# A change to a kernel

A Trainium2 kernel in Tile for eight cores. Each change is traced through the code before it is run; then its result is given, and at the end why.

## The inputs

From the reference program:

~~~python
kernel_name = 'mk_adj_preln_d1_adj_r2_568cc6'
_drawn_inputs = setup_float32
def setup_float32(seed: int=0):
    np.random.seed(seed)
    _w = jnp.asarray
    def _rec_inputs():
        import jax
        import jax.numpy as jnp
        _gk = jax.random.key(0)
        x = 7.22e-05 + 1 * jax.random.normal(jax.random.fold_in(_gk, 1), (4096, 256), jnp.float32)
        _a = jax.random.bernoulli(jax.random.fold_in(_gk, 2), 0.000488281, (4096, 4096))
        _a = jnp.logical_or(_a, jnp.eye(4096, dtype=bool))
        _af = _a.astype(jnp.float32)
        _af = _af * jax.random.uniform(jax.random.fold_in(_gk, 3), (4096, 4096), jnp.float32, 0.05, 1)
        adj = _af
        return (x, adj)
    x, adj = _rec_inputs()
    def _L0_gnn_setup():
        import jax, jax.numpy as jnp
        import numpy as np
        N = 8192
        F_IN = 256
        F_OUT = 256
        key = jax.random.key(0)
        k = jax.random.split(key, 6)
        h = jax.random.normal(k[0], (N, F_IN), dtype=jnp.float32)
        adj = jax.random.uniform(k[1], (N, N), dtype=jnp.float32)
        W_neigh = jax.random.normal(k[2], (F_OUT, F_IN), dtype=jnp.float32) * (1.0 / np.sqrt(F_IN))
        b_neigh = jax.random.normal(k[3], (F_OUT,), dtype=jnp.float32) * 0.01
        W_self = jax.random.normal(k[4], (F_OUT, F_IN), dtype=jnp.float32) * (1.0 / np.sqrt(F_IN))
        b_self = jax.random.normal(k[5], (F_OUT,), dtype=jnp.float32) * 0.01
        return {'h': h, 'adj': adj, 'W_neigh': W_neigh, 'b_neigh': b_neigh, 'W_self': W_self, 'b_self': b_self}
    _L0_gnn_all = _L0_gnn_setup()
    _L0_gnn_in = {k: v for k, v in _L0_gnn_all.items() if k in ('W_neigh', 'b_neigh', 'W_self', 'b_self')}
    del _L0_gnn_all
    return {'x': x, 'adj': adj, 'L0_gnn_W_neigh': _L0_gnn_in['W_neigh'], 'L0_gnn_b_neigh': _L0_gnn_in['b_neigh'], 'L0_gnn_W_self': _L0_gnn_in['W_self'], 'L0_gnn_b_self': _L0_gnn_in['b_self']}
def setup_float32(seed=0):
    import zlib
    import numpy as np
    out = dict(_drawn_inputs(seed))
    spreads = {}
    factors = {'L0_gnn_b_neigh': 8.0, 'L0_gnn_b_self': 8.0}
    for name, (base, spread) in spreads.items():
        noise = np.random.default_rng([zlib.crc32(name.encode()), seed]).standard_normal(out[name].shape)
        drawn = base * np.exp(spread * noise) if base else spread * noise
        out[name] = jnp.asarray(drawn.astype(out[name].dtype))
    for name, factor in factors.items():
        out[name] = (out[name] * factor).astype(out[name].dtype)
    return out
def setup_inputs():
    return {k: jnp.asarray(v).astype(jnp.bfloat16) for k, v in setup_float32(0).items()}
~~~

## The kernel

This version passes the check below.

~~~python
import concourse.bass as bass
import concourse.tile as tile
from concourse import mybir
from concourse.libnrt import PhysicalAddress, get_dma_mask_from_physical, logical_to_physical_core_id
from concourse.masks import make_identity
BF = mybir.dt.bfloat16
F32 = mybir.dt.float32
I32 = mybir.dt.int32
ALU = mybir.AluOpType
ACTF = mybir.ActivationFunctionType
ENG = mybir.EngineType
NR = 8
ND = 4
F = 256
RPC = 512
NB = RPC // 128
GW = 258
PW = 258
SYNC = mybir.DependencyInfo(mybir.DependencyClass.Sync, mybir.DependencyReason.DATA)
def input_shard_spec():
    return {"x": (("core_a", "core_b", "hbm"), None), "adj": (None, "core_a")}
def phys_of(arm, rank):
    base = arm.logical - arm.logical % NR
    return logical_to_physical_core_id(base + rank, arm.node_id_4 & 1, trn_type="TRN2")
def kernel(tc, ins, outs):
    nc = tc.nc
    x, adj = ins["x"], ins["adj"]
    wn, bn = ins["L0_gnn_W_neigh"], ins["L0_gnn_b_neigh"]
    ws, bs = ins["L0_gnn_W_self"], ins["L0_gnn_b_self"]
    out = outs[0]
    with (
        tc.sbuf_pool(name="const", bufs=1) as cp,
        tc.sbuf_pool(name="work", bufs=2) as wp,
        tc.psum_pool(name="pacc", bufs=4) as pacc,
        tc.psum_pool(name="pt", bufs=2) as ptp,
        tc.psum_pool(name="pm", bufs=2) as pmp,
        tc.manual_schedule(engines={ENG.PE, ENG.Activation, ENG.DVE, ENG.Pool, ENG.SP}),
    ):
        xk = cp.tile([128, NB, F], BF, name="xk")
        xv = x.rearrange("(I m e) f -> I m (e f)", I=2, e=2)
        wnat = [cp.tile([128, 2, F], BF, name=f"wnat{w}") for w in range(2)]
        nc.sync.dma_start(out=xk[:, 0], in_=xv[0, :, 0:F])
        nc.scalar.dma_start(out=wnat[0][:], in_=wn.rearrange("(b p) f -> p b f", p=128))
        nc.sync.dma_start(out=xk[:, 1], in_=xv[0, :, F:2 * F])
        A = [[[cp.tile([128, 8, cols], BF, name=f"A{h}{I}{c}") for c in range(RPC // cols)] for I in range(2)]
             for h, cols in enumerate((RPC // 2, RPC))]
        for arm in tc.SwitchCoreId([ENG.SP]):
            rank = arm.logical % NR
            for h in range(2):
                for I in range(2):
                    row = (rank if h else (rank + ND) % NR) * RPC + 256 * I
                    for c, a in enumerate(A[h][I]):
                        cols = a.shape[2]
                        for p in range(ND):
                            col = p * RPC + c * cols
                            nc.sync.dma_start(out=a[32 * p:32 * p + 32], in_=adj[row:row + 256, col:col + cols].rearrange("(r g) k -> r g k", g=8))
        warm = cp.tile([128, 512], BF, name="warm")
        nc.vector.memset(warm[:], 0.0)
        idb = cp.tile([128, 128], BF, name="idb")
        make_identity(nc, idb[:])
        nc.gpsimd.dma_start(out=xk[:, 2:4].rearrange("p e f -> p (e f)"), in_=xv[1])
        b2 = cp.tile([128, 2, F], BF, name="b2")
        GO = cp.tile([128, NB, GW], BF, name="GO")
        nc.gpsimd.memset(GO[:, :, F:GW], 1.0)
        nc.gpsimd.dma_start(out=wnat[1][:], in_=ws.rearrange("(b p) f -> p b f", p=128))
        nc.gpsimd.dma_start(out=b2[:, 0], in_=bn.rearrange("(o f) -> o f", o=1).broadcast_to([128, F]))
        nc.gpsimd.dma_start(out=b2[:, 1], in_=bs.rearrange("(o f) -> o f", o=1).broadcast_to([128, F]))
        PS = [cp.tile([128, PW], BF, name=f"PS{j}") for j in range(NB)]
        deg = cp.tile([128, NB], F32, name="deg")
        tiny = cp.tile([128, 1], F32, name="tiny")
        epst = cp.tile([128, 1], F32, name="epst")
        nc.vector.memset(epst[:], 1e-5)
        nc.scalar.activation(tiny[:], epst[:], ACTF.Sqrt)
        pwarm = pacc.tile([128, 512], F32, name="pwarm", tag="acc")
        def keep_warm(n, cols=512):
            for _ in range(n):
                nc.tensor.matmul(pwarm[:, 0:cols], lhsT=warm[:, 0:128], rhs=warm[:, 0:cols], start=True, stop=True)
        keep_warm(5)
        stats = cp.tile([128, NB, 6], F32, name="stats")
        mv = cp.tile([128, NB, 2], F32, name="mv")
        rstd = cp.tile([128, NB], F32, name="rstd")
        h = cp.tile([128, NB, F], BF, name="h")
        def stat(i):
            nc.vector.bn_stats(out=stats[:, i], in_=xk[:, i])
        def aggregate(i):
            nc.vector.bn_aggr(out=mv[:, i], in_=stats[:, i])
        def center(i):
            nc.vector.tensor_scalar(out=h[:, i], in0=xk[:, i], scalar1=mv[:, i, 0:1], scalar2=0.0, op0=ALU.subtract, op1=ALU.max)
        def deviation(i):
            nc.scalar.activation(rstd[:, i:i + 1], mv[:, i, 1:2], ACTF.Sqrt, bias=epst[:], scale=1.0)
        def reciprocal_std(i):
            nc.vector.reciprocal(rstd[:, i:i + 1], rstd[:, i:i + 1])
        wT = [cp.tile([128, 2, F], BF, name=f"wT{w}") for w in range(2)]
        def w_transpose(w):
            for fh in range(2):
                pw = pacc.tile([128, F], BF, name="pw", tag="acc")
                for ob in range(2):
                    nc.tensor.transpose(pw[:, ob * 128:(ob + 1) * 128], wnat[w][:, ob, fh * 128:(fh + 1) * 128], idb[:])
                nc.scalar.copy(wT[w][:, fh], pw[:])
        hT = cp.tile([128, 2, NB, 128], BF, name="hT")
        def h_transpose(i, evac=nc.scalar.copy):
            ph = ptp.tile([128, 2, 128], BF, name="ph", tag="t")
            for fh in range(2):
                nc.tensor.transpose(ph[:, fh], h[:, i, fh * 128:(fh + 1) * 128], idb[:])
            evac(hT[:, :, i], ph[:])
        def project(i, w, dst, pool=pmp, tag="m"):
            pg = pool.tile([128, F], F32, name="pg", tag=tag)
            for fh in range(2):
                nc.tensor.matmul(pg[:], lhsT=hT[:, fh, i], rhs=wT[w][:, fh], start=(fh == 0), stop=(fh == 1))
            nc.scalar.activation(dst, pg[:], ACTF.Copy, scale=rstd[:, i:i + 1])
        GM = [cp.tile([128, 4, GW], BF, name=f"GM{i}") for i in range(NB)]
        PT = [cp.tile([128, PW], BF, name=f"PT{j}") for j in range(NB)]
        OB = [[cp.tile([128, NR // n, F], BF, name=f"OB{j}{D}") for D in range(n)] for j, n in enumerate((1, 1, 1, 2))]
        with tc.collective(replica_groups=[list(range(NR))], shared_outs=[o[:] for o in GM + PT + sum(OB, [])], sems=NB + 2 + NB + 1 + 1) as cc:
            arrived_g, arrived_pt = cc.sems[0:NB], cc.sems[NB:NB + 2]
            arrived_ob = [cc.sems[6:7], cc.sems[7:8], cc.sems[8:9], cc.sems[9:11]]
            sent = cc.sems[11]
            def send_g(i):
                for arm in tc.SwitchCoreId([ENG.Pool]):
                    rank = arm.logical % NR
                    P = rank % ND
                    there = [PhysicalAddress.from_phys(phys_of(arm, rank - P + q)) for q in range(ND)]
                    def piece(u):
                        return ([GO[32 * u:32 * u + 32, i]],
                                [bass.Dst(GM[i][32 * P:32 * P + 32, u], rid=pa.rid, pnc=pa.pnc, write_sem=arrived_g[i].sem) for pa in there])
                    cc.remote_dma_fused([bass.RemoteDMATransfer(dma_engine_mask=0xFFFF, pieces=[piece(u) for u in range(4)])], local_sem=sent)
            AT = [[cp.tile([128, 8, 128], I32, name=f"AT{h}{i}") for i in range(NB)] for h in range(2)]
            def transpose_adj(h, i, I):
                parts = A[h][i // 2]
                src = parts[I if len(parts) == 2 else 0][:].bitcast(I32).rearrange("p (g e) (w c) -> p e w g c", e=2, c=32)[:, i % 2]
                if len(parts) == 1:
                    src = src[:, 4 * I:4 * I + 4]
                nc.vector.transpose(AT[h][i][:, 4 * I:4 * I + 4].rearrange("p w (r g) -> p w g r", g=4), src)
            selft = cp.tile([128, NB, F], F32, name="selft")
            def project_self(i):
                project(i, 1, selft[:, i], *((pmp, "m") if i >= 2 else (pacc, "acc")))
            stat(0)
            aggregate(0)
            deviation(0)
            center(0)
            w_transpose(0)
            stat(1)
            aggregate(1)
            h_transpose(0, nc.vector.tensor_copy)
            keep_warm(3, 128)
            reciprocal_std(0)
            center(1)
            deviation(1)
            project(0, 0, GO[:, 0, 0:F])
            send_g(0)
            stat(2)
            aggregate(2)
            h_transpose(1, nc.vector.tensor_copy)
            w_transpose(1)
            center(2)
            reciprocal_std(1)
            project(1, 0, GO[:, 1, 0:F])
            send_g(1)
            deviation(2)
            stat(3)
            h_transpose(2, nc.vector.tensor_copy)
            aggregate(3)
            center(3)
            reciprocal_std(2)
            project_self(0)
            project(2, 0, GO[:, 2, 0:F])
            send_g(2)
            transpose_adj(0, 0, 0)
            h_transpose(3)
            deviation(3)
            project_self(1)
            project_self(2)
            transpose_adj(0, 1, 0)
            reciprocal_std(3)
            for j, I in ((0, 1), (1, 1), (2, 0), (3, 0), (2, 1), (3, 1)):
                transpose_adj(0, j, I)
            for i in range(NB):
                cc.wait_inc(arrived_g[i], 64, acquire=[GM[i][:]])
            def mm(acc, h, j, i, first, last, cols=(0, GW - 1)):
                for u in range(4):
                    lw = AT[h][j][:, 4 * (i // 2) + u].bitcast(BF).rearrange("p (r e) -> p r e", e=2)[:, :, i % 2]
                    nc.tensor.matmul(acc[:], lhsT=lw, rhs=GM[i][:, u, cols[0]:cols[1]], start=(first and u == 0), stop=(last and u == 3))
            def send_partial(j):
                for arm in tc.SwitchCoreId([ENG.Pool]):
                    rank = arm.logical % NR
                    p1 = phys_of(arm, rank ^ ND)
                    pa = PhysicalAddress.from_phys(p1)
                    cc.remote_dma(PT[j][:], PS[j][:], remote_sem=arrived_pt[j // 2], pid=pa.pnc, routing_id=pa.rid, dma_engine_mask=get_dma_mask_from_physical(arm.pa.phys, p1), local_sem=sent)
            def partial(j, acc):
                nc.scalar.copy(PS[j][:, 0:F], acc[:, 0:F])
                d, hi, lo = deg[:, j:j + 1], PS[j][:, F:F + 1], PS[j][:, F + 1:F + 2]
                nc.scalar.activation(d, acc[:, F:F + 1], ACTF.Identity, bias=epst[:], scale=1.0)
                nc.scalar.copy(hi, d)
                nc.scalar.activation(lo, hi, ACTF.Identity, bias=d, scale=-1.0)
                send_partial(j)
            acc = [pacc.tile([128, GW - 1], F32, name="acc", tag="acc") for _ in range(2)]
            for i in range(NB):
                for j in range(2):
                    mm(acc[j], 0, j, i, i == 0, i == NB - 1)
                    if i == 0 and j == 0:
                        project(3, 0, GO[:, 3, 0:F])
                        send_g(3)
                        bsum = cp.tile([128, F], F32, name="bsum")
                        xb = cp.tile([128, NB, F], F32, name="xb")
                        nc.gpsimd.tensor_tensor(out=bsum[:], in0=b2[:, 0], in1=b2[:, 1], op=ALU.add)
                        for b in range(NB):
                            nc.gpsimd.tensor_tensor(out=xb[:, b], in0=xk[:, b], in1=bsum[:], op=ALU.add)
                if i == 1:
                    project_self(3)
            partial(0, acc[0])
            partial(1, acc[1])
            acc = [pacc.tile([128, GW - 1], F32, name="acc", tag="acc") for _ in range(2)]
            for I in range(2):
                for j in range(2):
                    for i in (2 * I, 2 * I + 1):
                        mm(acc[j], 0, j + 2, i, i == 0, i == NB - 1)
                    if I == 1:
                        partial(j + 2, acc[j])
            for i in range(NB):
                nc.vector.tensor_tensor(out=selft[:, i], in0=selft[:, i], in1=xb[:, i], op=ALU.add)
            outv = out.rearrange("(r I m e) f -> I e m r f", r=NR, I=2, e=2)
            def divide(j, sums, recip, cols):
                t = wp.tile([128, F], BF, name="t")
                n = cols[1] - cols[0]
                c = slice(*cols)
                nc.vector.scalar_tensor_tensor(out=t[:, 0:n], in0=sums, scalar=recip, in1=selft[:, j, c], op0=ALU.mult, op1=ALU.add)
                nc.vector.tensor_tensor(out=OB[j][0][:, 0, c], in0=t[:, 0:n], in1=xk[:, j, c], op=ALU.max)
            def finish(j, a):
                rd = wp.tile([128, 1], F32, name="rd")
                num = wp.tile([128, F], F32, name="num")
                nc.vector.tensor_tensor(out=rd[:], in0=a[:, F:F + 1], in1=pdeg[:, j:j + 1], op=ALU.add)
                nc.vector.tensor_tensor(out=num[:], in0=a[:, 0:F], in1=PT[j][:, 0:F], op=ALU.add)
                nc.vector.reciprocal(rd[:], rd[:])
                divide(j, num[:], rd[:], (0, F))
                deliver(j)
            def deliver(j, last=False):
                n = len(OB[j])
                for arm in tc.SwitchCoreId([ENG.Pool, ENG.SP]):
                    rank = arm.logical % NR
                    p0 = phys_of(arm, 0)
                    if rank == 0:
                        for D in range(n):
                            group = range(NR // n * D, NR // n * (D + 1))
                            got = sum(get_dma_mask_from_physical(phys_of(arm, r), p0).bit_count() for r in group if r)
                            cc.wait_inc(arrived_ob[j][D], got, acquire=[OB[j][D][:]])
                            nc.sync.dma_start(out=outv[j // 2, j % 2, :, group.start:group.stop], in_=OB[j][D][:])
                    else:
                        pa = PhysicalAddress.from_phys(p0)
                        D, slot = divmod(rank, NR // n)
                        cc.remote_dma(OB[j][D][:, slot], OB[j][0][:, 0], remote_sem=arrived_ob[j][D], pid=pa.pnc, routing_id=pa.rid,
                                      dma_engine_mask=get_dma_mask_from_physical(arm.pa.phys, p0), local_sem=sent)
                    if last:
                        total = NB * 16 + NB * 8 + (NB * get_dma_mask_from_physical(arm.pa.phys, p0).bit_count() if rank else 0)
                        cc.wait_inc(sent, total, acquire_for_writing=[GO[:]] + [p[:] for p in PS] + [o[:] for o in sum(OB, [])], block_collective=True)
            for h in range(2):
                cc.wait_inc(arrived_pt[h], 16, acquire=[PT[2 * h][:], PT[2 * h + 1][:]])
            pdeg = cp.tile([128, NB], F32, name="pdeg")
            own = [pacc.tile([128, GW - 1], F32, name="acc", tag="acc") for j in range(NB)]
            for j, I in ((0, 0), (0, 1), (1, 0), (1, 1)):
                transpose_adj(1, j, I)
            for j in range(NB - 1):
                nc.gpsimd.tensor_tensor(out=pdeg[:, j:j + 1], in0=PT[j][:, F:F + 1], in1=PT[j][:, F + 1:F + 2], op=ALU.add)
            for j in range(NB - 1):
                for i in range(NB):
                    mm(own[j], 1, j, i, i == 0, i == NB - 1)
                finish(j, own[j])
                if j < 2:
                    for I in range(2):
                        transpose_adj(1, j + 2, I)
            j = NB - 1
            low, high = own[j], pmp.tile([128, F // 2 + 1], F32, name="high", tag="m")
            cut = F // 2
            nc.tensor.matmul(high[:], lhsT=idb[:], rhs=PT[j][:, cut:F + 1], start=True, stop=False)
            nc.tensor.matmul(high[:, F - cut:], lhsT=idb[:], rhs=PT[j][:, F + 1:F + 2], start=False, stop=False)
            for i in range(NB):
                mm(high, 1, j, i, False, i == NB - 1, (cut, F + 1))
            nc.tensor.matmul(low[:, 0:cut], lhsT=idb[:], rhs=PT[j][:, 0:cut], start=True, stop=False)
            for i in range(NB):
                mm(low[:, 0:cut], 1, j, i, False, i == NB - 1, (0, cut))
            rd = wp.tile([128, 1], F32, name="rd")
            nc.vector.reciprocal(rd[:], high[:, F - cut:])
            divide(j, high[:, 0:F - cut], rd[:], (cut, F))
            divide(j, low[:, 0:cut], rd[:], (0, cut))
            deliver(j, last=True)
~~~

## The check

Each version is built for the chip and then run in the instruction-level simulator with its race detector on. The run must end, and the outputs must be finite and agree with the reference within bounds. A version can fail by a data race, a semaphore race, a deadlock, NaN or inf, wrong values, a read of memory that it has not written, or a refusal by the build. The simulator fills memory that was never written with NaN and refuses most reads of bytes that still belong to an earlier tile. Tile gives a tile its slot at its first write; tiles of one tag take their slots in the order in which the code first writes them, while other ready work may be reordered; a deadlock over slots is found when the kernel is built.

## Change 1, to the kernel above

~~~diff
--- before.py
+++ after.py
@@ -225,13 +225,22 @@
                 c = slice(*cols)
                 nc.vector.scalar_tensor_tensor(out=t[:, 0:n], in0=sums, scalar=recip, in1=selft[:, j, c], op0=ALU.mult, op1=ALU.add)
                 nc.vector.tensor_tensor(out=OB[j][0][:, 0, c], in0=t[:, 0:n], in1=xk[:, j, c], op=ALU.max)
-            def finish(j, a):
+            def gather_sums(j, a):
                 rd = wp.tile([128, 1], F32, name="rd")
                 num = wp.tile([128, F], F32, name="num")
                 nc.vector.tensor_tensor(out=rd[:], in0=a[:, F:F + 1], in1=pdeg[:, j:j + 1], op=ALU.add)
                 nc.vector.tensor_tensor(out=num[:], in0=a[:, 0:F], in1=PT[j][:, 0:F], op=ALU.add)
                 nc.vector.reciprocal(rd[:], rd[:])
+                return num, rd
+            def finish(j, a):
+                num, rd = gather_sums(j, a)
                 divide(j, num[:], rd[:], (0, F))
+                deliver(j)
+            def finish_aside(j, a):
+                num, rd = gather_sums(j, a)
+                nc.scalar.activation(num[:], num[:], ACTF.Copy, scale=rd[:])
+                nc.gpsimd.tensor_tensor(out=num[:], in0=num[:], in1=selft[:, j], op=ALU.add)
+                nc.gpsimd.tensor_tensor(out=OB[j][0][:, 0], in0=num[:], in1=xk[:, j], op=ALU.max)
                 deliver(j)
             def deliver(j, last=False):
                 n = len(OB[j])
@@ -263,10 +272,14 @@
             for j in range(NB - 1):
                 for i in range(NB):
                     mm(own[j], 1, j, i, i == 0, i == NB - 1)
-                finish(j, own[j])
-                if j < 2:
-                    for I in range(2):
-                        transpose_adj(1, j + 2, I)
+                if j == 0:
+                    finish_aside(j, own[j])
+                    for b, I in ((2, 0), (2, 1), (3, 0)):
+                        transpose_adj(1, b, I)
+                else:
+                    finish(j, own[j])
+                if j == 1:
+                    transpose_adj(1, 3, 1)
             j = NB - 1
             low, high = own[j], pmp.tile([128, F // 2 + 1], F32, name="high", tag="m")
             cut = F // 2
~~~

### Trace

1. The diff, hunk by hunk.
 - Hunk 1 splits `finish` into `gather_sums` (DVE work: `rd`, `num`, reciprocal) plus `divide` and `deliver`.
 - It also adds `finish_aside`: one ScalarE `activation` in place on `num`, two `gpsimd.tensor_tensor` ops (the second into `OB[j][0][:, 0]`), then `deliver(j)`. The tags touched are `rd`, `num` and `t` of `wp` (bufs=2). No PSUM tile, semaphore or shape is added.
 - Hunk 2 calls `finish_aside` for j = 0 and `finish` for j = 1, 2. It moves `transpose_adj(1, 3, 0)` from after j = 1 to after j = 0, using a loop name `b`.

2. Names. `gather_sums` reads `pdeg`, a closure name bound by `pdeg = cp.tile(...)` before the first call. `finish_aside` calls `deliver`, defined below it but before any call runs. `gather_sums` returns `num, rd`, and both callers unpack in that order. The name `b` was earlier the loop variable of the `xb` adds; no function called afterwards reads a free `b`. These names hold.

3. Are all AT blocks written before they are read? Before the loop, (1,0,0), (1,0,1), (1,1,0) and (1,1,1) are transposed.
 - Trip j = 0: `mm(own[0], 1, 0, ...)` reads AT[1][0]. Afterwards DVE writes AT[1][2] words 0-3, AT[1][2] words 4-7, and AT[1][3] words 0-3.
 - Trip j = 1 reads AT[1][1]. After it, `transpose_adj(1, 3, 1)` fills AT[1][3] words 4-7.
 - Trip j = 2 reads AT[1][2], where `4 * (i // 2) + u` runs 0 to 7, all written after trip 0. Nothing is transposed after it.
 - The tail reads AT[1][3], complete after trip 1.
 Eight blocks are written once each, in the code ahead of their readers. Every AT is its own const tile, so moving one write earlier overwrites nothing.

4. The source of the moved transpose. For h = 1, cols = 512, so `A[1][i // 2]` has one part. With i = 3 it is `A[1][1][0]`, `[:, i % 2]` picks e = 1, and I = 0 takes words 0-3. That tile is filled by SP loads at the start of the code, and Tile orders the DVE read after them. The same operands are used as before, only sooner on DVE.

5. Operand legality of the new ScalarE op: `nc.scalar.activation(num[:], num[:], ACTF.Copy, scale=rd[:])`. `num` is [128,256] fp32 in SBUF and `rd` is [128,1] fp32 in SBUF. The Trainium skill's ScalarE page gives scale as an immediate or a per-partition pointer, applied before the function, so the result is num * rd. Input and output are the same elements at the same step, so there is no shifted overlap. Copy is one of the fillers present in every table set, so the earlier Sqrt creates no missing-function case.

6. Operand legality of the Pool ops. The first has `num` fp32 + `selft[:, 0]` fp32 into `num`, all SBUF [128,256]. The second takes the max of `num` fp32 and `xk[:, 0]` bf16 into a bf16 [128,256] slice of OB. Pool has no PSUM access, so does any operand reach PSUM? The only PSUM reads are `a[:, F:F + 1]` and `a[:, 0:F]`, and these stay on DVE in `gather_sums`, one PSUM input each. Max on this engine is named by the GPSIMD page's selection table as possible but slower. The fp32/bf16 mix is also within the elementwise fp32 path. No accumulation is done in bf16.

7. Is the arithmetic equal? Before: t = bf16(num * rd + selft), then max(t, xk) in bf16. Now: max(num * rd + selft, xk) rounded once to bf16. `rd` is reciprocal(a_deg + pdeg), unchanged. Since xk is already bf16 and rounding is monotone, rounding before or after the max gives the same choice apart from tiny fp32 differences. `selft[:, 0]` already includes xb from the DVE loop before the sums. Values agree.

8. Ordering of the chain on `num`: DVE writes `num` and `rd`; ACT reads both and rewrites `num`; Pool reads and rewrites `num`; Pool reads `num` again. Could the second Pool op start before the first has landed? Each Q7 core serves its own 16 partitions, and both ops start at partition 0, so no core reads another's lines. Tile also tracks the RAW and generates the semaphore wherever one is needed. The ACT and DVE handoffs are cross-engine dependencies that Tile emits from the tile accesses.

9. Pool write of OB against the send. On ranks 1 to 7, `deliver(0)` issues `cc.remote_dma(OB[0][0][:, slot], OB[0][0][:, 0], ...)` from the Pool queue, right behind the Pool op that writes the source. Issue order alone would not protect it: a DMA engine reads memory independently of the Q7 cores. The source is a declared tile operand, however, so the DMA carries a RAW dependency on the max op's completion. Tile keeps the semaphore for this tracked dependency.

10. Rank 0: `cc.wait_inc(arrived_ob[0][0], got, acquire=[OB[0][0][:]])` and then `nc.sync.dma_start` reads slots 0-7. Slot 0 is the local write, now by Pool. The SP store reads the whole tile, so it depends on that Pool write as well as on the acquire. Remote ranks write slots 1 to 7 (divmod(rank, 8) gives D = 0, slot = rank). Those bytes are disjoint from slot 0, so changing the local writer creates no overlap.

11. Slots in `wp`. `num`: j = 0 first slot, j = 1 second, j = 2 the first again. The j = 2 write on DVE waits for the last reader of num0, now the Pool max. `rd`: j = 0, 1, 2 and the tail's rd, where j = 2 reuses rd0's slot after the ACT read. `t`: now only j = 1, 2 and twice for j = 3, one fewer tile than before.

12. Can those waits close a cycle? Pool's max for j = 0 needs ACT's scale, DVE's j = 0 sums and selft. ACT's earlier work ends with `partial(3, ...)`, which needs only first-half matmuls. On Pool, ahead of the max, stand the three pdeg adds, needing `arrived_pt`, and `send_partial`, needing ACT. None needs DVE work later than trip 0. DVE at j = 2 waits on Pool's j = 0 op, which lies earlier in every queue.

13. Cross-core progress. On rank 0, if the arrival wait of `deliver(0)` blocks Pool, the later Pool work is only `deliver(1..3)`; pdeg is already done. The other ranks' sends need work on their own engines, plus G pieces and partials sent by other ranks before this section. So no core waits on something rank 0 delivers late. The `sent` total stays the same: `finish_aside` still makes exactly one `deliver(0)`.

14. PSUM release. `own[0]` is read last by the two DVE adds in `gather_sums`, as before; ACT and Pool never touch it. The `acc` and `m` tags keep their first-write order, and no new ACT access to a bank exists against PE.

15. Weighing. No step found a fault. The riskiest new access is the Pool write of `OB[0][0][:, 0]` immediately before the Pool-issued remote DMA that reads it; it is closed by the DMA's declared source operand, which Tile tracks. A remaining doubt is a builder rule on the mixed-dtype Pool max, which no printed line suggests. The forecast is that the version will pass.

Verdict before the run: it passes the check (chance of passing: 88 in 100).

### Result

The version was refused by the build.

~~~text
AssertionError: tensor_tensor on nc.gpsimd: max with in0 dt.float32, in1 dt.bfloat16 and out dt.bfloat16 has no Pool-engine datapath: with a floating-point out the Pool engine runs only pow, or add, subtract and mult on floating-point inputs (neuron-cc: NCC_IBIR766 "the Pool engine only supports pow/add/subtract/mult for float TensorTensor", or NCC_IXCG966 / NCC_IXCG083 when in0 is a 32- or 64-bit integer); use nc.vector.tensor_tensor
~~~

## Trying a fix

The build names a Pool `tensor_tensor` with op max, in0 float32, in1 bfloat16 and out bfloat16. That is the last compute line of `finish_aside`, which change 1 added: in0 is `num`, in1 is `xk[:, j]`, out is `OB[j][0][:, 0]`. With a floating-point output, a Pool `tensor_tensor` runs only pow, or add, subtract and mult on floating-point inputs, so the op itself is refused; a different dtype would not cure max. The Pool add into `num` above it is allowed, as are the Pool adds for `bsum`, `xb` and `pdeg`. The repair has to supply the same maximum on an engine that has it. `divide` already takes this maximum on `nc.vector`, so only that line moves; the ScalarE scale and the Pool add stay aside.

~~~diff
--- before.py
+++ after.py
@@ -241,5 +241,5 @@
                 nc.scalar.activation(num[:], num[:], ACTF.Copy, scale=rd[:])
                 nc.gpsimd.tensor_tensor(out=num[:], in0=num[:], in1=selft[:, j], op=ALU.add)
-                nc.gpsimd.tensor_tensor(out=OB[j][0][:, 0], in0=num[:], in1=xk[:, j], op=ALU.max)
+                nc.vector.tensor_tensor(out=OB[j][0][:, 0], in0=num[:], in1=xk[:, j], op=ALU.max)
                 deliver(j)
             def deliver(j, last=False):
~~~

No Pool max remains, and the other Pool ops are floating-point adds. The vector max now waits for the Pool add, which waits for ScalarE and for earlier vector work only, so no cycle forms. The remote send and the rank 0 store wait for the vector write through the tile. The tile count is unchanged. The small risk left is a second refusal, hidden so far, of the in-place ScalarE scale; `project` already uses Copy with a pointer scale. Chance of passing: 93 in 100.

The patched version passed the check.

The run confirms that moving the max to `nc.vector` clears the refusal and that the in-place ScalarE scale and Pool add build and pass in the simulator; the patched version was not run on a chip. The patch cures the fault. DVE regains the max, ahead of the three transposes in the code. The Pool add does not wait for ScalarE and earlier vector work "only": in Pool's queue it also stands behind the `pdeg` adds, which wait for the partner's partials; none of that waits for the vector max, so there is still no cycle. "the other Pool ops are floating-point adds" holds only for Pool `tensor_tensor`; Pool also runs a memset.

## Why change 1 failed

The deciding rule comes from the build's message: a Pool `tensor_tensor` that writes a floating-point output has a short list of operations, and a maximum is not among them, while an add is. Before the change the elementwise maximum into `OB` was issued on DVE by `divide`, and Pool's own `tensor_tensor` lines were all adds, so the rule was never met.

On a chip. The build refuses this version, so no program exists and nothing reaches a chip.

The trace in hindsight. Step 6 went wrong. It asked whether an operand reached PSUM and whether the dtypes could mix, then held that max "is named by the GPSIMD page's selection table as possible but slower". That table only advises VectorE for "Elementwise add/mul/max on a tile" over GPSIMD; it grants no Pool max. The operation itself was never tested as legal for the engine.

The printed code gave a warning: every Pool `tensor_tensor` in the passing kernel is an `ALU.add`, and its elementwise maxima run on `nc.vector`. That is only a hint; the rule itself comes from the message. Step 15 named a "mixed-dtype Pool max" as the remaining doubt and set it aside because "no printed line suggests" a rule, which closes a check on an absence.

Step 13 supposed that the arrival wait of `deliver(0)` might block Pool. By default `cc.wait_inc` executes nothing and holds no engine; only the final call has `block_collective=True`. That slip does not affect the result.

To carry over. When a change moves an elementwise instruction to the Pool engine, check its operation as well as its memories and dtypes: by the build's message, a Pool `tensor_tensor` with a floating-point out runs only pow, or add, subtract and mult on floating-point inputs, so a `tensor_tensor` max with such an out belongs on `nc.vector`.
